# A change to a kernel

A Trainium2 kernel in Tile for eight cores. Each change is traced through the code before it is run; then its result is given, and at the end why.

## The inputs

From the reference program:

~~~python
kernel_name = 'mk_prb_d1_jaxref_r8_bd8a87'
~~~

The reference program's inputs, by name, type and shape, before any split over the cores:

~~~text
L0_attn_x: bfloat16 [8, 512, 128]
L0_attn_W1q: bfloat16 [128, 128]
L0_attn_b1q: bfloat16 [128]
L0_attn_W2q: bfloat16 [128, 128]
L0_attn_b2q: bfloat16 [128]
L0_attn_W1k: bfloat16 [128, 128]
L0_attn_b1k: bfloat16 [128]
L0_attn_W2k: bfloat16 [128, 128]
L0_attn_b2k: bfloat16 [128]
L0_attn_W1v: bfloat16 [128, 128]
L0_attn_b1v: bfloat16 [128]
L0_attn_W2v: bfloat16 [128, 128]
L0_attn_b2v: bfloat16 [128]
L0_attn_ln_w: bfloat16 [128]
L0_attn_ln_b: bfloat16 [128]
L0_ffn_Ws1: bfloat16 [128, 512]
L0_ffn_bs1: bfloat16 [512]
L0_ffn_Ws2: bfloat16 [256, 128]
L0_ffn_bs2: bfloat16 [128]
L0_ffn_We1: bfloat16 [12, 128, 768]
L0_ffn_be1: bfloat16 [12, 768]
L0_ffn_We2: bfloat16 [12, 384, 128]
L0_ffn_be2: bfloat16 [12, 128]
L0_ffn_Wr: bfloat16 [128, 12]
L0_ffn_br: bfloat16 [12]
~~~

## The kernel

This version passes the check below. Parts that the changes do not touch are left out, as marked.

~~~python
import numpy as np
import concourse.bass as bass
import concourse.replica_groups as rg
from concourse import mybir
from concourse.ap import dram_disjoint_views
from concourse.libnrt import PhysicalAddress
BF = mybir.dt.bfloat16
F32 = mybir.dt.float32
AF = mybir.ActivationFunctionType
OP = mybir.AluOpType
ET = mybir.EngineType
E = 12
C = 128
TAU = 1.5
SCALE = float(1.0 / np.sqrt(np.float32(128 * 256)))
WIN = ((0, 48), (0, 96), (32, 128), (80, 128))
REACH = ((0, 1), (1, 2, 0), (2, 1, 3), (3, 2))
X = 32
def input_shard_spec():
    return {"L0_attn_x": (("core_a", "core_b", "hbm"), None, None)}
def _rank_phys(arm, r):
    return rg.logical_to_physical_core_id(arm.logical - arm.logical % 8 + r, arm.node_id_4)
def kernel(tc, ins, outs):
    nc = tc.nc
    out = outs[0]
    A = {k[len("L0_attn_"):]: v for k, v in ins.items() if k.startswith("L0_attn_")}
    Fn = {k[len("L0_ffn_"):]: v for k, v in ins.items() if k.startswith("L0_ffn_")}
    v, s, g, t_, sy = nc.vector, nc.scalar, nc.gpsimd, nc.tensor, nc.sync
    with (
        tc.sbuf_pool(name="const", bufs=1) as cp,
        tc.sbuf_pool(name="work", bufs=1) as wp,
        tc.sbuf_pool(name="rot", bufs=3) as rp,
        tc.psum_pool(name="ps", bufs=1) as pp,
    ):
        banks = [k % 6 for k in range(12)] + [1, 3, 0, 4, 5, 1, 0, 2, 3, 1, 2, 3, 0, 5, 1, 2, 3, 4, 5, 1, 2, 3, 1, 0, 5, 3, 4, 1, 2, 0, 5, 4, 3, 0, 2, 1, 3, 2, 5, 3, 4, 5, 2, 1, 0, 3, 2, 5, 3, 1]
        taken = []
        def pt(name, shape=(128, 512), dt=F32):
            k = len(taken)
            taken.append(name)
            return pp.tile(list(shape), dt, name=name, tag="bank%d" % (banks[k] if k < len(banks) else k % 6), bufs=1)
        ordered = tc.manual_schedule(engines={ET.PE, ET.Activation, ET.DVE, ET.Pool, ET.SP})
        ordered.__enter__()
        x = cp.tile([128, 4, 128], BF, name="x")
        sy.dma_start(out=x[:].rearrange("p (u j) d -> p u j d", j=2), in_=A["x"][0].rearrange("(u p j) d -> p u j d", p=128, j=2))
        be1 = cp.tile([128, 768], BF, name="be1")
        rows = cp.tile([128, 128], BF, name="rows")
        onesb = cp.tile([128, 128], BF, name="onesb")
        mhalf = cp.tile([128, 4], F32, name="mhalf")
        nones = cp.tile([128, 128], BF, name="nones")
        P1 = wp.tile([128, 6, 128, 2], BF, name="P1")
        P2 = wp.tile([128, 6, 128, 2], BF, name="P2")
        P03 = wp.tile([128, 6, 128, 2], BF, name="P03")
        P = (P03, P1, P2, P03)
# ... lines 54 to 59 left out
        Px = wp.tile([128, 2, 128], BF, name="Px")
        ax = wp.tile([128, 3, 128], BF, name="ax")
        offs = cp.tile([128, 5, E], BF, name="offs")
        thr = cp.tile([128, 9], F32, name="thr")
        BD = cp.tile([128, 4, 128], BF, name="BD")
        wcat = cp.tile([128, 4, 32], BF, name="wcat")
# ... lines 66 to 68 left out
        warm = cp.tile([128, 4], F32, name="warm")
        s.activation(out=warm[:], in_=mhalf[:], func=AF.Gelu)
        s.activation(out=be1[:].rearrange("p (a b) -> p a b", b=128), in_=zero.to_broadcast([128, 6, 128]), func=AF.Copy, scale=0.0)
        R = {n: k for k, n in enumerate(("b1v", "b1q", "b1k", "b2q", "b2k", "b2v", "bs1"))}
        def load_row(eng, n, src):
            k = src[:].shape[0] // 128
            r = R[n]
            eng.dma_start(out=rows[r:r + k, :], in_=src[:].rearrange("(r p) -> r p", p=128))
        Wr = cp.tile([128, E], BF, name="Wr")
        br = cp.tile([128, E], BF, name="br")
        W = {n: cp.tile([128, 128], BF, name=n) for n in ("W1q", "W1k", "W1v", "W2q", "W2k", "W2v")}
# ... lines 80 to 90 left out
        Ws1 = cp.tile([128, 2, 2, 128], BF, name="Ws1")
        sy.dma_start(out=Ws1[:], in_=Fn["Ws1"][:, :].rearrange("d (k j p) -> d k j p", k=2, j=2))
        W1 = cp.tile([128, E, 2, 128, 3], BF, name="W1")
        W2 = cp.tile([128, E, 3, 128], BF, name="W2")
        Ws2 = cp.tile([128, 2, 128], BF, name="Ws2")
        lnw = cp.tile([128, 128], BF, name="lnw")
        def load_w1(a, b):
            sy.dma_start(out=W1[:, a:b], in_=Fn["We1"][a:b].rearrange("e d (k p j) -> d e k p j", k=2, j=3))
        def load_w2(a, b):
            sy.dma_start(out=W2[:, a:b], in_=Fn["We2"][a:b].rearrange("e (p j) d -> p e j d", j=3))
# ... lines 101 to 111 left out
        W1x = cp.tile([128, 2, 128, 3], BF, name="W1x")
        W2x = cp.tile([128, 3, 128], BF, name="W2x")
        idx = wp.tile([128, 8], mybir.dt.uint32, name="idx")
        ident = cp.tile([128, 128], BF, name="ident")
        g.affine_select(out=ident[:], in_=onesb[:], pattern=[[-1, 128]], compare_op=OP.is_equal, fill=0.0, base=0, channel_multiplier=1)
        mle = cp.tile([128, 128], BF, name="mle")
# ... lines 118 to 120 left out
        own = cp.tile([128, 128], BF, name="own")
        v.scalar_tensor_tensor(out=own[:], in0=ident[:], scalar=129.0, in1=mle[:], op0=OP.mult, op1=OP.subtract)
        cen = cp.tile([128, 128], BF, name="cen")
        v.scalar_tensor_tensor(out=cen[:], in0=onesb[:], scalar=-1.0 / 128, in1=ident[:], op0=OP.mult, op1=OP.add)
        dummy = pt("dummy")
        def spin(n):
            for _ in range(n):
                t_.matmul(dummy[:], lhsT=onesb[:], rhs=nones[:].unsqueeze(1).to_broadcast([128, 4, 128]), start=True, stop=True)
        spin(4)
        smp = pt("smp")
        t_.matmul(smp[:, 0:E], lhsT=cen[:], rhs=Wr[:], start=True, stop=True)
        whl = wp.tile([128, 2, E], BF, name="whl")
        s.copy(out=whl[:, 0, :], in_=smp[:, 0:E])
        xTp = pt("xTp", shape=(128, 4, 128), dt=BF)
        for t in range(4):
            t_.transpose(xTp[:, t, :], x[:, t, :], ident[:])
        xT = wp.tile([128, 512], BF, name="xT")
# ... lines 138 to 144 left out
        acc = [pp.tile([128, 2, 128], F32, name="acc%d" % u, tag="acc", bufs=2) for u in range(2)]
        for u in range(2):
            t_.matmul(acc[u][:], lhsT=ident[:], rhs=x[:, 2 * u:2 * u + 2, :], start=True, stop=False)
        spin(1)
        st1 = wp.tile([128, 4, 6], F32, name="st1")
        mv1 = wp.tile([128, 4, 2], F32, name="mv1")
        ve1 = wp.tile([128, 4], F32, name="ve1")
        rstd1 = wp.tile([128, 4], F32, name="rstd1")
        bve = wp.tile([128, 4, E], F32, name="bve")
        def stats_of(u):
            for t in (2 * u, 2 * u + 1):
                v.bn_stats(out=st1[:, t, :], in_=x[:, t, :])
            for t in (2 * u, 2 * u + 1):
                v.bn_aggr(out=mv1[:, t, :], in_=st1[:, t, :])
            hs = slice(2 * u, 2 * u + 2)
            v.tensor_scalar(out=ve1[:, hs], in0=mv1[:, hs, 1], scalar1=1e-5, scalar2=None, op0=OP.add)
            g.tensor_tensor(out=rstd1[:, hs], in0=ve1[:, hs], in1=mhalf[:, hs], op=OP.pow)
        def bve_of(u):
            hs = slice(2 * u, 2 * u + 2)
            v.tensor_tensor(out=bve[:, hs], in0=ve1[:, hs].unsqueeze(2).to_broadcast([128, 2, E]), in1=br[:].unsqueeze(1).to_broadcast([128, 2, E]), op=OP.mult)
# ... lines 165 to 172 left out
        iotaT = cp.tile([128, 512], BF, name="iotaT")
        g.iota(iotaT[:], pattern=[[1, 512]], base=-256, channel_multiplier=0, allow_small_or_imprecise_dtypes=True)
        cat = cp.tile([128, 4, E, 2], BF, name="cat")
        g.iota(cat[:, :, :, 0:1], pattern=[[128, 4], [0, E], [0, 1]], base=-256, channel_multiplier=1, allow_small_or_imprecise_dtypes=True)
        pcol = cp.tile([128, 1], F32, name="pcol")
        g.iota(pcol[:], pattern=[[0, 1]], base=0, channel_multiplier=1, allow_small_or_imprecise_dtypes=True)
        g.tensor_scalar(out=offs[:, 4, :], in0=iotaT[:, 256:256 + E], scalar1=1.0 / 2048, scalar2=None, op0=OP.mult)
        lgp = [pt("lgp%d" % u, shape=(128, 2, E)) for u in range(2)]
# ... lines 181 to 184 left out
        cmpv = cp.tile([128, 2, 128, 2], BF, name="cmpv")
        nmr1 = wp.tile([128, 4], F32, name="nmr1")
        brs = wp.tile([128, 4, E], F32, name="brs")
        z = wp.tile([128, 4, E], F32, name="z")
        m8 = wp.tile([128, 4, 8], F32, name="m8")
        top = wp.tile([128, 4, 2, E], BF, name="top")
        rk = wp.tile([128, 4, E], BF, name="rk")
        dn = wp.tile([128, 2, E], F32, name="dn")
        xn = wp.tile([128, 4, 128], BF, name="xn")
        xnT = wp.tile([128, 512], BF, name="xnT")
        xnTp = [pt("xnTp%d" % u, shape=(128, 2, 128), dt=BF) for u in range(2)]
        M = top[:, :, 1, :]
        def brs_of(u):
            hs = slice(2 * u, 2 * u + 2)
            v.tensor_tensor(out=brs[:, hs], in0=bve[:, hs], in1=rstd1[:, hs].unsqueeze(2).to_broadcast([128, 2, E]), op=OP.mult)
        def nmr_of(u):
            hs = slice(2 * u, 2 * u + 2)
            v.scalar_tensor_tensor(out=nmr1[:, hs], in0=mv1[:, hs, 0], scalar=-1.0, in1=rstd1[:, hs], op0=OP.mult, op1=OP.mult)
        def z_of(u):
            hs = slice(2 * u, 2 * u + 2)
            v.tensor_tensor(out=z[:, hs], in0=lgp[u][:], in1=brs[:, hs], op=OP.add)
        def max_of(u):
            for t in (2 * u, 2 * u + 1):
                v.max(out=m8[:, t, :], in_=z[:, t, :])
        def top_of(u):
            hs = slice(2 * u, 2 * u + 2)
            v.tensor_tensor(out=top[:, hs], in0=z[:, hs].unsqueeze(2).to_broadcast([128, 2, 2, E]), in1=m8[:, hs, 0:2].unsqueeze(3).to_broadcast([128, 2, 2, E]), op=OP.is_ge)
        def xn_of(t):
            s.activation(out=xn[:, t, :], in_=x[:, t, :], func=AF.Identity, bias=nmr1[:, t:t + 1], scale=rstd1[:, t:t + 1])
        def xn_transpose(t):
            t_.transpose(xnTp[t // 2][:, t % 2, :], xn[:, t, :], ident[:])
        def xnT_evac(u):
            s.copy(out=xnT[:, 256 * u:256 * u + 256], in_=xnTp[u][:].rearrange("p t c -> p (t c)"))
        def build_p(t):
            a, b = WIN[t]
            v.tensor_tensor(
                out=P[t][:, :, a:b, :],
                in0=rk[:, t, :].rearrange("p (g e) -> p g e", e=2).unsqueeze(2).to_broadcast([128, 6, b - a, 2]),
                in1=cmpv[:, t // 2, a:b, :].unsqueeze(1).to_broadcast([128, 6, b - a, 2]),
                op=OP.is_equal,
            )
# ... lines 226 to 240 left out
        xn_transpose(0)
        t_.matmul(cda[:], lhsT=own[:], rhs=M[:, 0:2], start=True, stop=False)
        t_.matmul(cda[:, 1], lhsT=nones[:], rhs=M[:, 0], start=False, stop=True)
        xn_transpose(1)
        spin(1)
# ... lines 246 to 250 left out
        cdb = pt("cdb", shape=(128, 2, E))
        t_.matmul(cdb[:], lhsT=own[:], rhs=M[:, 2:4], start=True, stop=False)
        t_.matmul(cdb[:, 0], lhsT=nones[:], rhs=M[:, 3], start=False, stop=True)
        dnp = pt("dnp", shape=(128, 2, E))
        t_.matmul(dnp[:], lhsT=own[:], rhs=M[:, 2:4], start=True, stop=False)
        t_.matmul(dnp[:, 0], lhsT=nones[:], rhs=M[:, 3], start=False, stop=False)
        for k in range(2):
            t_.matmul(dnp[:], lhsT=nones[:], rhs=M[:, k].unsqueeze(1).to_broadcast([128, 2, E]), start=False, stop=k == 1)
        xn_transpose(3)
        cnt = pt("cnt", shape=(128, 5, E))
        t_.matmul(cnt[:], lhsT=onesb[:], rhs=offs[:], start=True, stop=False)
        t_.matmul(cnt[:, 0:2], lhsT=onesb[:], rhs=M[:, 0].unsqueeze(1).to_broadcast([128, 2, E]), start=False, stop=False)
        t_.matmul(cnt[:, 2:4], lhsT=onesb[:], rhs=M[:, 3].unsqueeze(1).to_broadcast([128, 2, E]), start=False, stop=False)
# ... lines 264 to 273 left out
        dz = wp.tile([128, 4], F32, name="dz")
        g.tensor_tensor(out=dz[:], in0=m8[:, :, 0], in1=m8[:, :, 1], op=OP.subtract)
        dr = wp.tile([128, 4], F32, name="dr")
        g.tensor_tensor(out=dr[:], in0=dz[:], in1=rstd1[:], op=OP.mult)
        msk = cp.tile([128, 2, 2, 128], BF, name="msk")
        g.tensor_copy(out=msk[:, 0], in_=mle[:].unsqueeze(1).to_broadcast([128, 2, 128]))
        g.tensor_tensor(out=msk[:, 1, 0, :], in0=mle[:], in1=ident[:], op=OP.subtract)
        th = wp.tile([128, 4], F32, name="th")
        s.activation(out=th[:], in_=dr[:], func=AF.Tanh, scale=0.5 / TAU)
        cnts = wp.tile([128, 5, E], F32, name="cnts")
        s.copy(out=cnts[:], in_=cnt[:])
        btp = pt("btp", shape=(128, 16), dt=BF)
        t_.transpose(btp[:], rows[0:16, :], ident[0:16, 0:16])
        bcol = wp.tile([128, 16], F32, name="bcol")
        s.copy(out=bcol[:], in_=btp[:])
        becol = wp.tile([128, 6, E], F32, name="becol")
        w2 = wp.tile([128, 4], F32, name="w2")
        g.tensor_scalar(out=w2[:], in0=th[:], scalar1=-0.5, scalar2=0.5, op0=OP.mult, op1=OP.add)
        e1t = wp.tile([128, 4, E], F32, name="e1t")
        g.tensor_tensor(out=e1t[:], in0=top[:, :, 0, :], in1=th[:].unsqueeze(2).to_broadcast([128, 4, E]), op=OP.mult)
        mw = wp.tile([128, 4, E], F32, name="mw")
# ... lines 295 to 298 left out
        b2vb = wp.tile([128, 1], BF, name="b2vb")
        g.tensor_copy(out=b2vb[:], in_=bcol[:, R["b2v"]:R["b2v"] + 1])
        bqs = wp.tile([128, 1], F32, name="bqs")
        g.tensor_scalar(out=bqs[:], in0=bcol[:, R["b2q"]:R["b2q"] + 1], scalar1=SCALE, scalar2=None, op0=OP.mult)
        g.tensor_copy(out=msk[:, 1, 1, :], in_=mle[:])
        def bc(n, k=0):
            return bcol[:, R[n] + k:R[n] + k + 1]
        hps, hT = {}, {}
        bep = {}
        def be_columns():
            bep[0] = pt("bep", shape=(128, 6, E))
            b1 = be1[:].rearrange("e (k p j) -> e k p j", k=2, j=3)
            for k in range(2):
                for j in range(3):
                    t_.matmul(bep[0][:, 3 * k + j, :], lhsT=b1[:, k, :, j], rhs=ident[:, 0:E], start=True, stop=True)
        def be_evac():
            s.copy(out=becol[:], in_=bep[0][:])
        def hid(n):
            hps[n] = pt("h" + n)
            hid_half(n, 0)
        def hid_half(n, u):
            t_.matmul(hps[n][:, 256 * u:256 * u + 256], lhsT=W["W1" + n][:], rhs=xnT[:, 256 * u:256 * u + 256], start=True, stop=True)
        def hid_gelu(n):
            hT[n] = wp.tile([128, 512], BF, name="hT" + n)
            s.activation(out=hT[n][:], in_=hps[n][:], func=AF.Gelu, bias=bc("b1" + n))
        xg = wp.tile([128, E, C], BF, name="xg")
        xgp = {}
        def gather(ch, ts):
            if ch not in xgp:
                xgp[ch] = pt("xgp%d" % ch, shape=(128, 6, 32, 2))
            need = REACH[ch]
            for t in ts:
                a, b = max(WIN[t][0], 32 * ch), min(WIN[t][1], 32 * ch + 32)
                o = xgp[ch][:, :, a - 32 * ch:b - 32 * ch, :]
                t_.matmul(o, lhsT=xn[:, t, :], rhs=P[t][:, :, a:b, :], start=t == need[0], stop=t == need[-1])
        def copy(eng, o, i):
            (eng.copy if eng is s else eng.tensor_copy)(out=o, in_=i)
        def gather_evac(ch, eng):
            copy(eng, xg[:, :, 32 * ch:32 * ch + 32].rearrange("p (g e) c -> p g c e", e=2), xgp[ch][:])
        wTb = {}
        wT = wp.tile([128, 128], BF, name="wT")
        def w_transpose():
            wTb[0] = pt("wTp", shape=(128, 128), dt=BF)
            t_.transpose(wTb[0][:], wcat[:].rearrange("p t e -> p (t e)"), ident[:])
        def w_evac(eng):
            copy(eng, wT[:], wTb[0][:])
        def acc_bias():
            for u in range(2):
                t_.matmul(acc[u][:], lhsT=wT[:], rhs=BD[:, 2 * u:2 * u + 2, :], start=False, stop=False)
        qT = wp.tile([128, 512], BF, name="qT")
        kT = wp.tile([128, 512], BF, name="kT")
        vv = wp.tile([128, 4, 128], BF, name="vv")
        qkv = {}
        cenb = {}
        W2vT = wp.tile([128, 128], BF, name="W2vT")
        W2vc = wp.tile([128, 128], BF, name="W2vc")
        def wv_transpose():
            cenb[0] = pt("wvT", shape=(128, 128), dt=BF)
            t_.transpose(cenb[0][:], W["W2v"][:], ident[:])
        def wv_tevac(eng):
            copy(eng, W2vT[:], cenb[0][:])
        def wv_center():
            cenb[1] = pt("wvc", shape=(128, 128))
            t_.matmul(cenb[1][:], lhsT=W2vT[:], rhs=cen[:], start=True, stop=True)
        def wv_evac(eng):
            copy(eng, W2vc[:], cenb[1][:])
        def v_mm():
            vps = qkv["v"] = pt("vps")
            t_.matmul(vps[:], lhsT=b2vb[:].to_broadcast([128, 128]), rhs=cen[:].unsqueeze(1).to_broadcast([128, 4, 128]), start=True, stop=False)
            for t in range(4):
                t_.matmul(vps[:, t * 128:(t + 1) * 128], lhsT=hT["v"][:, t * 128:(t + 1) * 128], rhs=W2vc[:], start=False, stop=t == 3)
        def v_evac(eng):
            copy(eng, vv[:].rearrange("p t d -> p (t d)"), qkv["v"][:])
        def qk_mm(n):
            qkv[n] = pt(n + "ps")
            t_.matmul(qkv[n][:], lhsT=W["W2" + n][:], rhs=hT[n][:], start=True, stop=True)
        def q_evac(eng):
            if eng is s:
                s.activation(out=qT[:], in_=qkv["q"][:], func=AF.Identity, bias=bqs[:], scale=SCALE)
            else:
                v.tensor_scalar(out=qT[:], in0=qkv["q"][:], scalar1=SCALE, scalar2=bqs[:], op0=OP.mult, op1=OP.add)
        def k_evac(eng):
            if eng is s:
                s.activation(out=kT[:], in_=qkv["k"][:], func=AF.Identity, bias=bc("b2k"))
            else:
                v.tensor_scalar(out=kT[:], in0=qkv["k"][:], scalar1=bc("b2k"), scalar2=None, op0=OP.add)
        tkb = {}
        def slots(es):
            if not tkb:
                tkb[0] = pt("tkp", shape=(128, E, 2, 2))
            for e in es:
                o = tkb[0][:, e]
                for t in (1, 2):
                    t_.matmul(o, lhsT=P[t][:, e // 2, :, e % 2], rhs=cat[:, t, e, :].unsqueeze(1).to_broadcast([128, 2, 2]), start=t == 1, stop=False)
                t_.matmul(o, lhsT=P03[:, e // 2, :, e % 2], rhs=cat[:, 0::3, e, :], start=False, stop=True)
        def slots_evac(h, eng):
            ps = slice(64 * h, 64 * h + 64)
            copy(eng, tk[ps], tkb[0][ps, :, h, :])
        tk = wp.tile([128, E, 2], F32, name="tk")
        hg, ha, gg, ac, y, PT = {}, {}, {}, {}, {}, {}
        def Hg(e):
            hg[e] = pt("hg", shape=(128, 3, C))
            for j in range(3):
                t_.matmul(hg[e][:, j, :], lhsT=W1[:, e, 1, :, j], rhs=xg[:, e, :], start=True, stop=True)
        def Ha(e):
            ha[e] = pt("ha", shape=(128, 4, C))
            for j in range(3):
                t_.matmul(ha[e][:, j, :], lhsT=W1[:, e, 0, :, j], rhs=xg[:, e, :], start=True, stop=True)
        def G(e, j):
            if e not in gg:
                gg[e] = rp.tile([128, 3, C], BF, name="gg", bufs=4)
            s.activation(out=gg[e][:, j, :], in_=hg[e][:, j, :], func=AF.Gelu, bias=becol[:, 3 + j, e:e + 1])
        def Mu(e, j):
            if e not in ac:
                ac[e] = rp.tile([128, 3, C], BF, name="ac", bufs=4)
            v.scalar_tensor_tensor(out=ac[e][:, j, :], in0=ha[e][:, j, :], scalar=becol[:, j, e:e + 1], in1=gg[e][:, j, :], op0=OP.add, op1=OP.mult)
        def Y(e):
            yp = ha[e][:, 3, :]
            for j in range(3):
                t_.matmul(yp, lhsT=ac[e][:, j, :], rhs=W2[:, e, j, :], start=j == 0, stop=j == 2)
        def weigh(eng, o, i, w):
            if eng is s:
                s.activation(out=o, in_=i, func=AF.Copy, scale=w)
            else:
                v.tensor_scalar(out=o, in0=i, scalar1=w, scalar2=None, op0=OP.mult)
        def Ye(e, eng):
            y[e] = wp.tile([128, 128], BF, name="y%d" % e)
            weigh(eng, y[e][:], ha[e][:, 3, :], tk[:, e, 1:2])
        def T(e, eng):
            PT[e] = wp.tile([128, 512], BF, name="PT%d" % e)
            eng.tensor_scalar(out=PT[e][:], in0=iotaT[:], scalar1=tk[:, e, 0:1], scalar2=None, op0=OP.is_equal)
        def Co(e, u, stop):
            for j in range(2):
                t = 2 * u + j
                t_.matmul(acc[u][:, j, :], lhsT=PT[e][:, t * 128:(t + 1) * 128], rhs=y[e][:], start=False, stop=stop and j == 1)
        ST, scp = {}, {}
        def score(j):
            n = 512 - 256 * (j // 2)
            scp[j] = pt("sc%d" % j)
            t_.matmul(scp[j][:, 0:n], lhsT=kT[:, j * 128:(j + 1) * 128], rhs=qT[:, 512 - n:], start=True, stop=True)
        def score_mask(j):
            ST[j] = wp.tile([128, 512 - 256 * (j // 2)], BF, name="ST%d" % j)
            v.tensor_tensor(out=ST[j][:, 0:256], in0=scp[j][:, 0:256], in1=msk[:, j % 2].rearrange("p a b -> p (a b)"), op=OP.mult)
        def score_rest(j, eng):
            copy(eng, ST[j][:, 256:512], scp[j][:, 256:512])
        sq2 = wp.tile([128, 128], BF, name="sq2")
        ss2 = wp.tile([128, 4], F32, name="ss2")
        ve2 = wp.tile([128, 4], F32, name="ve2")
        ow = wp.tile([128, 4, 128], BF, name="ow")
        on = wp.tile([128, 4, 128], BF, name="on")
        rstd2 = wp.tile([128, 4], F32, name="rstd2")
        ops = {}
        def attend():
            ops[0] = pt("ops")
            for i in range(4):
                js = range(2) if i < 2 else range(4)
                for j in js:
                    o = (i - 2 * (j // 2)) * 128
                    t_.matmul(ops[0][:, i * 128:(i + 1) * 128], lhsT=ST[j][:, o:o + 128], rhs=vv[:, j, :], start=j == 0, stop=j == js[-1])
        def ln2_square(t, eng):
            i = ops[0][:, t * 128:(t + 1) * 128]
            s.activation(out=sq2[:], in_=i, func=AF.Square, accum_out=ss2[:, t:t + 1])
        def ln2_rstd():
            g.tensor_scalar(out=ve2[:], in0=ss2[:], scalar1=1.0 / 128, scalar2=1e-5, op0=OP.mult, op1=OP.add)
            g.tensor_tensor(out=rstd2[:], in0=ve2[:], in1=mhalf[:], op=OP.pow)
        def ln2_norm(t, eng):
            weigh(eng, on[:, t, :], ops[0][:, t * 128:(t + 1) * 128], rstd2[:, t:t + 1])
        def ln2_weigh(u):
            hs = slice(2 * u, 2 * u + 2)
            g.tensor_tensor(out=ow[:, hs], in0=on[:, hs], in1=lnw[:].unsqueeze(1).to_broadcast([128, 2, 128]), op=OP.mult)
        def ln2_add(u):
            t_.matmul(acc[u][:], lhsT=ident[:], rhs=ow[:, 2 * u:2 * u + 2], start=False, stop=False)
        xp = {}
        mm = wp.tile([128, 16], F32, name="mm")
        over = wp.tile([128, 9], F32, name="over")
        flag = wp.tile([128, 1], F32, name="flag")
        idxf = wp.tile([128, 1], F32, name="idxf")
        oh = wp.tile([128, E], BF, name="oh")
        eqx = wp.tile([128, 1], BF, name="eqx")
        moh = wp.tile([128, 2, E], BF, name="moh")
        zz = wp.tile([128, 2, 3, E], F32, name="zz")
        rw = wp.tile([128, 2, 3], BF, name="rw")
        xgx = wp.tile([128, X], BF, name="xgx")
        tkx = wp.tile([128, 2], F32, name="tkx")
        gx = wp.tile([128, 3, X], BF, name="gx")
        yx = wp.tile([128, 128], BF, name="yx")
        PTx = wp.tile([128, 512], BF, name="PTx")
        def fullest(k):
            if k == 0:
                v.max(out=mm[:, 0:8], in_=cnts[:, 4])
            if k == 1:
                v.max_index(out=idx[:], in_max=mm[:, 0:8], in_values=cnts[:, 4])
            if k == 2:
                v.max(out=mm[:, 8:16], in_=cnts[:, 0:4].rearrange("p a e -> p (a e)"))
            if k == 3:
                v.scalar_tensor_tensor(out=over[:], in0=mm[:, 0:9], scalar=1.0, in1=thr[:], op0=OP.mult, op1=OP.is_gt, accum_out=flag[:])
        def x_load():
            reg = nc.values_load(idx[0:1, 0:1], engines=[ET.SP], min_val=0, max_val=E - 1)
            sy.dma_start(out=W1x[:], in_=Fn["We1"][bass.ds(reg, 1)].rearrange("e d (k p j) -> d (e k) p j", k=2, j=3))
            sy.dma_start(out=W2x[:], in_=Fn["We2"][bass.ds(reg, 1)].rearrange("e (p j) d -> p (e j) d", j=3))
        def x_pick():
            g.tensor_copy(out=idxf[:], in_=idx[:, 0:1])
            g.tensor_scalar(out=oh[:], in0=iotaT[:, 256:256 + E], scalar1=idxf[:], scalar2=None, op0=OP.is_equal)
            g.tensor_tensor(out=moh[:], in0=M[:, 2:4], in1=oh[:].unsqueeze(1).to_broadcast([128, 2, E]), op=OP.mult)
            g.tensor_scalar(out=eqx[:], in0=pcol[:], scalar1=idxf[:], scalar2=None, op0=OP.is_equal)
            for t in range(2):
                g.tensor_tensor(out=zz[:, t, 0:2], in0=cat[:, 2 + t].rearrange("p e k -> p k e"), in1=oh[:].unsqueeze(1).to_broadcast([128, 2, E]), op=OP.mult)
        def x_place(k):
            if k == 0:
                v.scalar_tensor_tensor(out=zz[:, :, 2], in0=dn[:], scalar=1.0, in1=moh[:], op0=OP.subtract, op1=OP.mult)
            if k == 1:
                with nc.allow_low_precision("one term of each sum is not 0"):
                    v.tensor_reduce(out=rw[:], in_=zz[:], axis=mybir.AxisListType.X, op=OP.add)
            if k == 2:
                v.tensor_tensor(out=Px[:, :, 0:X], in0=iotaT[:, 256 - X:256].unsqueeze(1).to_broadcast([128, 2, X]), in1=rw[:, :, 2].unsqueeze(2).to_broadcast([128, 2, X]), op=OP.is_equal)
        def x_gather():
            b = xp["g"] = pt("xpg", shape=(128, X + 2))
            for t in range(2):
                t_.matmul(b[:, 0:X], lhsT=xn[:, 2 + t, :], rhs=Px[:, t, 0:X], start=t == 0, stop=t == 1)
            for t in range(2):
                t_.matmul(b[:, X:X + 2], lhsT=Px[:, t, :], rhs=rw[:, t, 0:2], start=t == 0, stop=t == 1)
        def x_evac(eng):
            copy(eng, xgx[:], xp["g"][:, 0:X])
            copy(eng, tkx[:], xp["g"][:, X:X + 2])
        def x_hid():
            b = xp["h"] = pt("xph", shape=(128, 6 * X + 128))
            for k in (1, 0):
                for j in range(3):
                    o = b[:, (3 * k + j) * X:(3 * k + j + 1) * X]
                    t_.matmul(o, lhsT=be1[:].rearrange("e (k p j) -> e k p j", k=2, j=3)[:, k, :, j], rhs=eqx[:].to_broadcast([128, X]), start=True, stop=False)
                    t_.matmul(o, lhsT=W1x[:, k, :, j], rhs=xgx[:], start=False, stop=True)
        def x_gelu():
            s.activation(out=gx[:].rearrange("p j c -> p (j c)"), in_=xp["h"][:, 3 * X:6 * X], func=AF.Gelu)
        def x_mul():
            v.tensor_tensor(out=ax[:, :, 0:X], in0=xp["h"][:, 0:3 * X].rearrange("p (j c) -> p j c", j=3), in1=gx[:], op=OP.mult)
        def x_out():
            o = xp["h"][:, 6 * X:]
            for j in range(3):
                t_.matmul(o, lhsT=ax[:, j, :], rhs=W2x[:, j, :], start=j == 0, stop=j == 2)
        def x_yevac(eng):
            weigh(eng, yx[:], xp["h"][:, 6 * X:], tkx[:, 1:2])
        def x_T(eng):
            eng.tensor_scalar(out=PTx[:], in0=iotaT[:], scalar1=tkx[:, 0:1], scalar2=None, op0=OP.is_equal)
        def x_co(u, stop):
            for j in range(2):
                t = 2 * u + j
                t_.matmul(acc[u][:, j, :], lhsT=PTx[:, t * 128:(t + 1) * 128], rhs=yx[:], start=False, stop=stop and j == 1)
        def spill(tail):
            fl = nc.values_load(flag[0:1, 0:1].bitcast(mybir.dt.int32), engines=[ET.PE, ET.Activation, ET.DVE], min_val=0, max_val=2 ** 31 - 1, skip_runtime_bounds_check_because="only compared with 0")
            with tc.If(fl > 0, preferred_fallthrough_block=False) as cmp:
                rest = wp.tile([128, 4, E], F32, name="rest")
                inx = wp.tile([128, 2, 2], F32, name="inx")
                for t, (a, b) in enumerate(WIN):
                    v.tensor_scalar(out=rest[:, t], in0=rk[:, t], scalar1=float(129 - b if t < 2 else a + 1), scalar2=None, op0=OP.is_lt)
                v.tensor_tensor(out=rest[:], in0=rest[:], in1=M, op=OP.mult)
                v.tensor_scalar(out=inx[:, 0], in0=rw[:, :, 2], scalar1=-0.5, scalar2=None, op0=OP.is_lt)
                v.tensor_scalar(out=inx[:, 1], in0=rw[:, :, 2], scalar1=-0.5 - X, scalar2=None, op0=OP.is_gt)
                v.tensor_tensor(out=inx[:, 0], in0=inx[:, 0], in1=inx[:, 1], op=OP.mult)
                ohx = wp.tile([128, 2, E], F32, name="ohx")
                v.tensor_tensor(out=ohx[:], in0=oh[:].unsqueeze(1).to_broadcast([128, 2, E]), in1=inx[:, 0].unsqueeze(2).to_broadcast([128, 2, E]), op=OP.mult)
                v.tensor_tensor(out=rest[:, 2:4], in0=rest[:, 2:4], in1=ohx[:], op=OP.subtract)
                v.tensor_tensor(out=rest[:], in0=rest[:], in1=cat[:, :, :, 1], op=OP.mult)
                fg = wp.tile([128, 512], BF, name="fg")
                fa = wp.tile([128, 3, 512], BF, name="fa")
                fy = wp.tile([128, 4, 128], BF, name="fy")
                for e in range(E):
                    for j in range(3):
                        pg, pa = pt("fpg"), pt("fpa")
                        t_.matmul(pg[:], lhsT=W1[:, e, 1, :, j], rhs=xnT[:], start=True, stop=True)
                        t_.matmul(pa[:], lhsT=W1[:, e, 0, :, j], rhs=xnT[:], start=True, stop=True)
                        s.activation(out=fg[:], in_=pg[:], func=AF.Gelu, bias=becol[:, 3 + j, e:e + 1])
                        v.scalar_tensor_tensor(out=fa[:, j], in0=pa[:], scalar=becol[:, j, e:e + 1], in1=fg[:], op0=OP.add, op1=OP.mult)
                    py = pt("fpy", shape=(128, 4, 128))
                    for t in range(4):
                        for j in range(3):
                            t_.matmul(py[:, t], lhsT=fa[:, j, t * 128:(t + 1) * 128], rhs=W2[:, e, j, :], start=j == 0, stop=j == 2)
                    v.tensor_tensor(out=fy[:], in0=py[:], in1=rest[:, :, e].unsqueeze(2).to_broadcast([128, 4, 128]), op=OP.mult)
                    for u in range(2):
                        t_.matmul(acc[u][:], lhsT=ident[:], rhs=fy[:, 2 * u:2 * u + 2], start=False, stop=False)
                tail()
            with cmp.Else():
                tail()
        shp, sa, sg = {}, {}, {}
        def sh(j, k):
            shp[j, k] = pt("sh%d%d" % (j, k))
            t_.matmul(shp[j, k][:], lhsT=Ws1[:, k, j, :], rhs=xnT[:], start=True, stop=True)
        def sh_gelu(j):
            sg[j] = wp.tile([128, 512], BF, name="sg%d" % j)
            s.activation(out=sg[j][:], in_=shp[j, 1][:], func=AF.Gelu, bias=bc("bs1", 2 + j))
        def sh_mul(j):
            sa[j] = wp.tile([128, 512], BF, name="sa%d" % j)
            v.scalar_tensor_tensor(out=sa[j][:], in0=shp[j, 0][:], scalar=bc("bs1", j), in1=sg[j][:], op0=OP.add, op1=OP.mult)
        def sh_add(j, u):
            for t in (2 * u, 2 * u + 1):
                t_.matmul(acc[u][:, t - 2 * u, :], lhsT=sa[j][:, t * 128:(t + 1) * 128], rhs=Ws2[:, j, :], start=False, stop=False)
        res = [wp.tile([128, 2, 128], BF, name="res%d" % u) for u in range(2)]
        wv_transpose()
        hid("q")
        hid("k")
        hid_half("k", 1)
        wv_tevac(s)
        hid_half("q", 1)
        hid("v")
        hid_gelu("k")
        gather(0, (0, 1))
        sh(0, 1)
        hid_gelu("q")
        hid_half("v", 1)
        gather(2, (2,))
        qk_mm("k")
        sh_gelu(0)
        fullest(0)
        gather(2, (1,))
        fullest(2)
        fullest(1)
        x_load()
        qk_mm("q")
        k_evac(v)
        gather_evac(0, s)
        x_pick()
        gather(2, (3,))
        slots(range(2))
        slots(range(2, E))
        q_evac(s)
        fullest(3)
        gather_evac(2, v)
        hid_gelu("v")
        wv_center()
        score(0)
        slots_evac(0, v)
        wv_evac(v)
        sh(1, 0)
        slots_evac(1, s)
        score_mask(0)
        sh(1, 1)
        T(0, g)
        v_mm()
        T(1, v)
        score_rest(0, s)
        T(10, v)
        sh_gelu(1)
        x_place(0)
        score(2)
        T(4, v)
        gather(3, (3,))
        gather(3, (2,))
        x_place(1)
        v_evac(s)
        score_mask(2)
        score(1)
        gather(1, (1,))
        x_place(2)
        T(7, g)
        gather_evac(3, s)
        sh_mul(1)
        gather(1, (2,))
        x_gather()
        gather(1, (0,))
        sh(0, 0)
        x_evac(s)
        score_mask(1)
        w_transpose()
        gather_evac(1, s)
        sh_add(1, 1)
        sh_add(1, 0)
        sh_mul(0)
        be_columns()
        w_evac(s)
        score(3)
        score_rest(1, s)
        Hg(1)
        T(6, g)
        Ha(1)
        be_evac()
        score_mask(3)
        G(1, 0)
        Hg(5)
        Ha(5)
        T(9, v)
        G(1, 1)
        Hg(3)
        Mu(1, 0)
        G(1, 2)
        Hg(4)
        Mu(1, 1)
        G(5, 0)
        sh_add(0, 0)
        sh_add(0, 1)
        G(5, 1)
        Mu(1, 2)
        Ha(4)
        T(5, g)
        G(5, 2)
        Mu(5, 0)
        Y(1)
        G(3, 0)
        Mu(5, 1)
        Ha(3)
        G(4, 0)
        Mu(5, 2)
        G(4, 1)
        Ye(1, v)
        Y(5)
        G(4, 2)
        Mu(4, 0)
        Hg(8)
        G(3, 1)
        Mu(3, 0)
        Co(1, 0, False)
        T(2, g)
        G(3, 2)
        Ha(8)
        Ye(5, v)
        Co(1, 1, False)
        G(8, 0)
        Mu(3, 1)
        Hg(0)
        G(8, 1)
        Mu(4, 1)
        Co(5, 0, False)
        G(8, 2)
        Ha(0)
        Mu(4, 2)
        Co(5, 1, False)
        G(0, 0)
        Mu(3, 2)
        Hg(6)
        G(0, 1)
        Y(4)
        Mu(8, 2)
        x_T(g)
        G(0, 2)
        Y(3)
        Mu(8, 1)
        G(6, 0)
        acc_bias()
        Ye(4, v)
        G(6, 1)
        Hg(11)
        Ye(3, v)
        G(6, 2)
        Co(4, 0, False)
        Mu(0, 1)
        Co(4, 1, False)
        G(11, 0)
        Hg(10)
        Mu(0, 2)
        G(11, 1)
        Ha(10)
        Mu(0, 0)
        attend()
        T(8, g)
        G(10, 0)
        Mu(8, 0)
        G(10, 1)
        Mu(10, 0)
        G(10, 2)
        Mu(10, 1)
        G(11, 2)
        Y(0)
        Ha(11)
        Mu(10, 2)
        ln2_square(2, s)
        Y(8)
        Ye(0, v)
        ln2_square(1, s)
        Hg(7)
        Mu(11, 2)
        T(3, g)
        Y(10)
        Ye(8, s)
        Ha(7)
        Mu(11, 1)
        ln2_square(0, s)
        Co(0, 0, False)
        Ye(10, v)
        Co(8, 0, False)
        G(7, 0)
        Ha(6)
        Mu(11, 0)
        G(7, 1)
        Co(0, 1, False)
        Co(10, 1, False)
        Mu(7, 0)
        ln2_square(3, s)
        Co(10, 0, False)
        Y(11)
        Mu(6, 2)
        G(7, 2)
        Hg(2)
        ln2_rstd()
        Mu(7, 1)
        Co(8, 1, False)
        Ye(11, s)
        Ha(2)
        Mu(7, 2)
        G(2, 0)
        Co(3, 0, False)
        Mu(6, 1)
        x_hid()
        G(2, 1)
        Mu(6, 0)
        G(2, 2)
        Y(7)
        Mu(2, 0)
        Co(3, 1, False)
        x_gelu()
        Y(6)
        T(11, g)
        Mu(2, 1)
        Ye(7, s)
        Hg(9)
        x_mul()
        Ye(6, s)
        Mu(2, 2)
        Ha(9)
        G(9, 0)
        Co(7, 1, False)
        ln2_norm(0, v)
        Co(6, 1, False)
        G(9, 1)
        Co(7, 0, False)
        Mu(9, 0)
        G(9, 2)
        x_out()
        Mu(9, 1)
        Y(2)
        ln2_norm(1, s)
        Co(6, 0, False)
        Mu(9, 2)
        ln2_norm(2, s)
        Co(11, 0, False)
        ln2_weigh(0)
        Co(11, 1, False)
        x_yevac(v)
        ln2_norm(3, s)
        Y(9)
        Ye(2, v)
        x_co(1, False)
        ln2_weigh(1)
        x_co(0, False)
        Ye(9, v)
        Co(2, 0, False)
        Co(2, 1, False)
        ln2_add(1)
        def tail():
            Co(9, 0, True)
            v.tensor_tensor(out=res[0][:], in0=acc[0][:], in1=ow[:, 0:2], op=OP.add)
            Co(9, 1, True)
            s.copy(out=res[1][:], in_=acc[1][:])
        spill(tail)
        ordered.__exit__(None, None, None)
        every = [wp.tile([128, 8, 2, 128], BF, name="every%d" % u) for u in range(2)]
        views = dram_disjoint_views(out[:, :, :], 6)
        ov = [w.rearrange("r (u p j) d -> p r u j d", p=128, j=2) for w in views]
        with tc.collective(replica_groups=[list(range(8))], shared_outs=[w[:] for w in every], sems=4) as cc:
            for arm in tc.SwitchCoreId([ET.Pool, ET.SP]):
                me = arm.logical % 8
                if me:
                    dst = _rank_phys(arm, 0)
                    pa = PhysicalAddress.from_phys(dst, node_id=arm.pa.node_id)
                    mask = rg.get_dma_mask_from_physical(arm.pa.phys, dst)
                    for u in range(2):
                        for h in range(2):
                            ps = slice(64 * h, 64 * h + 64)
# ... lines 864 to 875 left out
~~~

## The check

Each version is built for the chip and then run in the instruction-level simulator with its race detector on. The run must end, and the outputs must be finite and agree with the reference within bounds. A version can fail by a data race, a semaphore race, a deadlock, NaN or inf, wrong values, a read of memory that it has not written, or a refusal by the build. The simulator fills memory that was never written with NaN and refuses most reads of bytes that still belong to an earlier tile. Tile gives a tile its slot at its first write; tiles of one tag take their slots in the order in which the code first writes them, while other ready work may be reordered; a deadlock over slots is found when the kernel is built. The race detector takes semaphore waits and drains, with what follows from them, as order. Queue order serves between TensorE's matmuls and transposes, except in the row-tile case below; on another engine it does not order a compute instruction's write after an earlier compute instruction's read, whatever the distance. It also counts as data races, when nothing orders them, two engines on one PSUM bank and 32-partition quadrant, reads included; two matmuls from different row tiles of one tiling mode into one bank and quadrant; and two Pool instructions in which different Q7 cores both read or both write the same 16 partitions, the cores being counted from each operand's start partition. A wait on an engine's compute instruction covers its earlier compute instructions. Most reads of SBUF or PSUM bytes last written under another tensor's name are refused, padding included.

## Change 1, to the kernel above

~~~diff
--- before.py
+++ after.py
@@ -29,10 +29,9 @@
     with (
         tc.sbuf_pool(name="const", bufs=1) as cp,
         tc.sbuf_pool(name="work", bufs=1) as wp,
-        tc.sbuf_pool(name="rot", bufs=3) as rp,
         tc.psum_pool(name="ps", bufs=1) as pp,
     ):
-        banks = [k % 6 for k in range(12)] + [1, 3, 0, 4, 5, 1, 0, 2, 3, 1, 2, 3, 0, 5, 1, 2, 3, 4, 5, 1, 2, 3, 1, 0, 5, 3, 4, 1, 2, 0, 5, 4, 3, 0, 2, 1, 3, 2, 5, 3, 4, 5, 2, 1, 0, 3, 2, 5, 3, 1]
+        banks = [k % 6 for k in range(12)] + [1, 3, 0, 4, 5, 1, 3, 2, 0, 3, 5, 4, 2, 5, 3, 0, 4, 2, 0, 3, 1, 4, 2, 5, 0, 3, 2, 4, 0, 3, 2, 4, 0, 5, 1, 4, 0, 3, 2, 4, 5, 2, 0, 3, 2, 4, 3, 5, 4, 0]
         taken = []
         def pt(name, shape=(128, 512), dt=F32):
             k = len(taken)
@@ -406,11 +405,11 @@
                 t_.matmul(ha[e][:, j, :], lhsT=W1[:, e, 0, :, j], rhs=xg[:, e, :], start=True, stop=True)
         def G(e, j):
             if e not in gg:
-                gg[e] = rp.tile([128, 3, C], BF, name="gg", bufs=4)
+                gg[e] = wp.tile([128, 3, C], BF, name="gg%d" % e)
             s.activation(out=gg[e][:, j, :], in_=hg[e][:, j, :], func=AF.Gelu, bias=becol[:, 3 + j, e:e + 1])
         def Mu(e, j):
             if e not in ac:
-                ac[e] = rp.tile([128, 3, C], BF, name="ac", bufs=4)
+                ac[e] = wp.tile([128, 3, C], BF, name="ac%d" % e)
             v.scalar_tensor_tensor(out=ac[e][:, j, :], in0=ha[e][:, j, :], scalar=becol[:, j, e:e + 1], in1=gg[e][:, j, :], op0=OP.add, op1=OP.mult)
         def Y(e):
             yp = ha[e][:, 3, :]
@@ -543,8 +542,9 @@
             for j in range(2):
                 t = 2 * u + j
                 t_.matmul(acc[u][:, j, :], lhsT=PTx[:, t * 128:(t + 1) * 128], rhs=yx[:], start=False, stop=stop and j == 1)
-        def spill(tail):
-            fl = nc.values_load(flag[0:1, 0:1].bitcast(mybir.dt.int32), engines=[ET.PE, ET.Activation, ET.DVE], min_val=0, max_val=2 ** 31 - 1, skip_runtime_bounds_check_because="only compared with 0")
+        def spill_flag():
+            return nc.values_load(flag[0:1, 0:1].bitcast(mybir.dt.int32), engines=[ET.PE, ET.Activation, ET.DVE], min_val=0, max_val=2 ** 31 - 1, skip_runtime_bounds_check_because="only compared with 0")
+        def spill(fl, tail):
             with tc.If(fl > 0, preferred_fallthrough_block=False) as cmp:
                 rest = wp.tile([128, 4, E], F32, name="rest")
                 inx = wp.tile([128, 2, 2], F32, name="inx")
@@ -593,260 +593,261 @@
                 t_.matmul(acc[u][:, t - 2 * u, :], lhsT=sa[j][:, t * 128:(t + 1) * 128], rhs=Ws2[:, j, :], start=False, stop=False)
         res = [wp.tile([128, 2, 128], BF, name="res%d" % u) for u in range(2)]
         wv_transpose()
-        hid("q")
         hid("k")
+        hid("v")
         hid_half("k", 1)
         wv_tevac(s)
-        hid_half("q", 1)
-        hid("v")
+        hid_half("v", 1)
+        hid("q")
         hid_gelu("k")
         gather(0, (0, 1))
-        sh(0, 1)
+        gather(1, (1,))
+        hid_gelu("v")
+        hid_half("q", 1)
+        qk_mm("k")
+        sh(1, 1)
         hid_gelu("q")
-        hid_half("v", 1)
-        gather(2, (2,))
-        qk_mm("k")
-        sh_gelu(0)
         fullest(0)
-        gather(2, (1,))
+        gather(1, (2,))
         fullest(2)
+        k_evac(v)
+        slots(range(2))
+        gather(1, (0,))
+        slots(range(2, E))
+        gather_evac(0, s)
+        sh_gelu(1)
         fullest(1)
         x_load()
+        gather_evac(1, v)
+        x_pick()
+        w_transpose()
+        be_columns()
+        fullest(3)
+        slots_evac(0, s)
+        sh(0, 1)
+        slots_evac(1, s)
+        w_evac(s)
+        gather(3, (3,))
+        be_evac()
+        T(0, v)
+        gather(3, (2,))
+        sh_gelu(0)
+        T(2, v)
+        wv_center()
+        sh(0, 0)
+        T(5, v)
+        gather(2, (2,))
+        gather_evac(3, s)
+        T(4, g)
+        T(6, v)
+        gather(2, (1,))
+        x_place(0)
+        gather(2, (3,))
+        sh_mul(0)
         qk_mm("q")
-        k_evac(v)
-        gather_evac(0, s)
-        x_pick()
-        gather(2, (3,))
-        slots(range(2))
-        slots(range(2, E))
+        gather_evac(2, s)
+        sh(1, 0)
         q_evac(s)
-        fullest(3)
-        gather_evac(2, v)
-        hid_gelu("v")
-        wv_center()
+        x_place(1)
+        Hg(3)
+        sh_mul(1)
+        Hg(2)
+        T(3, g)
+        sh_add(0, 0)
+        G(3, 0)
+        Ha(3)
+        G(3, 1)
+        x_place(2)
         score(0)
-        slots_evac(0, v)
         wv_evac(v)
-        sh(1, 0)
-        slots_evac(1, s)
+        G(3, 2)
+        score(3)
+        Mu(3, 0)
+        sh_add(1, 1)
+        G(2, 0)
+        score(1)
         score_mask(0)
-        sh(1, 1)
-        T(0, g)
+        G(2, 1)
+        Hg(5)
+        score_mask(3)
+        G(2, 2)
+        sh_add(0, 1)
+        sh_add(1, 0)
+        T(10, g)
+        G(5, 0)
+        score_rest(0, v)
+        score(2)
+        G(5, 1)
+        Hg(6)
+        Mu(3, 2)
+        G(5, 2)
         v_mm()
-        T(1, v)
-        score_rest(0, s)
-        T(10, v)
-        sh_gelu(1)
-        x_place(0)
-        score(2)
-        T(4, v)
-        gather(3, (3,))
-        gather(3, (2,))
-        x_place(1)
-        v_evac(s)
         score_mask(2)
-        score(1)
-        gather(1, (1,))
-        x_place(2)
+        G(6, 0)
+        Mu(3, 1)
+        G(6, 1)
+        Hg(1)
+        score_mask(1)
+        Ha(1)
+        G(6, 2)
+        Y(3)
+        G(1, 0)
+        T(9, g)
+        v_evac(v)
+        Ha(2)
+        G(1, 1)
+        G(1, 2)
+        Mu(2, 2)
+        score_rest(1, s)
+        Hg(4)
+        Mu(2, 0)
+        Hg(9)
+        Ye(3, s)
+        Mu(1, 0)
+        Ha(4)
+        G(4, 0)
+        Mu(1, 1)
+        Co(3, 1, False)
+        G(9, 0)
+        T(1, g)
+        attend()
+        Mu(4, 0)
+        G(9, 1)
+        Mu(1, 2)
+        G(4, 1)
+        Mu(2, 1)
+        G(4, 2)
+        Co(3, 0, False)
+        Mu(4, 1)
+        G(9, 2)
+        Y(1)
+        Hg(8)
+        Mu(4, 2)
+        ln2_square(1, s)
+        Y(2)
+        Ye(1, v)
+        ln2_square(0, s)
         T(7, g)
-        gather_evac(3, s)
-        sh_mul(1)
-        gather(1, (2,))
-        x_gather()
-        gather(1, (0,))
-        sh(0, 0)
-        x_evac(s)
-        score_mask(1)
-        w_transpose()
-        gather_evac(1, s)
-        sh_add(1, 1)
-        sh_add(1, 0)
-        sh_mul(0)
-        be_columns()
-        w_evac(s)
-        score(3)
-        score_rest(1, s)
-        Hg(1)
-        T(6, g)
-        Ha(1)
-        be_evac()
-        score_mask(3)
-        G(1, 0)
-        Hg(5)
+        Ha(9)
+        Y(4)
+        Ye(2, v)
+        ln2_square(3, s)
+        Co(1, 0, False)
+        Mu(9, 1)
+        G(8, 0)
+        Ha(8)
+        Mu(9, 2)
+        Co(2, 1, False)
+        G(8, 1)
+        Hg(11)
+        Mu(9, 0)
+        G(8, 2)
+        acc_bias()
+        Ye(4, s)
+        Mu(8, 1)
+        Co(2, 0, False)
+        Ha(11)
+        G(11, 0)
+        Mu(8, 2)
+        T(8, g)
+        Y(9)
+        G(11, 1)
+        Mu(8, 0)
+        Co(4, 1, False)
+        Co(4, 0, False)
+        G(11, 2)
+        Mu(11, 0)
         Ha(5)
-        T(9, v)
-        G(1, 1)
-        Hg(3)
-        Mu(1, 0)
-        G(1, 2)
-        Hg(4)
-        Mu(1, 1)
-        G(5, 0)
-        sh_add(0, 0)
-        sh_add(0, 1)
-        G(5, 1)
-        Mu(1, 2)
-        Ha(4)
-        T(5, g)
-        G(5, 2)
-        Mu(5, 0)
-        Y(1)
-        G(3, 0)
-        Mu(5, 1)
-        Ha(3)
-        G(4, 0)
-        Mu(5, 2)
-        G(4, 1)
-        Ye(1, v)
-        Y(5)
-        G(4, 2)
-        Mu(4, 0)
-        Hg(8)
-        G(3, 1)
-        Mu(3, 0)
-        Co(1, 0, False)
-        T(2, g)
-        G(3, 2)
-        Ha(8)
-        Ye(5, v)
-        Co(1, 1, False)
-        G(8, 0)
-        Mu(3, 1)
-        Hg(0)
-        G(8, 1)
-        Mu(4, 1)
-        Co(5, 0, False)
-        G(8, 2)
-        Ha(0)
-        Mu(4, 2)
-        Co(5, 1, False)
-        G(0, 0)
-        Mu(3, 2)
-        Hg(6)
-        G(0, 1)
-        Y(4)
-        Mu(8, 2)
-        x_T(g)
-        G(0, 2)
-        Y(3)
-        Mu(8, 1)
-        G(6, 0)
-        acc_bias()
-        Ye(4, v)
-        G(6, 1)
-        Hg(11)
-        Ye(3, v)
-        G(6, 2)
-        Co(4, 0, False)
-        Mu(0, 1)
-        Co(4, 1, False)
-        G(11, 0)
-        Hg(10)
-        Mu(0, 2)
-        G(11, 1)
-        Ha(10)
-        Mu(0, 0)
-        attend()
-        T(8, g)
-        G(10, 0)
-        Mu(8, 0)
-        G(10, 1)
-        Mu(10, 0)
-        G(10, 2)
-        Mu(10, 1)
-        G(11, 2)
-        Y(0)
-        Ha(11)
-        Mu(10, 2)
+        Ye(9, s)
+        Mu(11, 1)
+        Y(8)
         ln2_square(2, s)
-        Y(8)
-        Ye(0, v)
-        ln2_square(1, s)
         Hg(7)
         Mu(11, 2)
-        T(3, g)
+        Co(9, 1, False)
+        Ye(8, s)
+        Mu(5, 2)
+        Co(9, 0, False)
+        Ha(7)
+        G(7, 0)
+        ln2_rstd()
+        Mu(5, 0)
+        Y(11)
+        G(7, 1)
+        Mu(5, 1)
+        fl = spill_flag()
+        Co(8, 0, False)
+        Co(8, 1, False)
+        G(7, 2)
+        Mu(7, 0)
+        x_gather()
+        Co(1, 1, False)
+        Ye(11, s)
+        Y(5)
+        Mu(7, 1)
+        x_evac(s)
+        Ha(6)
+        Mu(7, 2)
+        Hg(10)
+        Ye(5, s)
+        T(11, g)
+        Mu(6, 1)
+        Ha(10)
+        G(10, 0)
+        Y(7)
+        Mu(6, 0)
+        Co(5, 0, False)
+        G(10, 1)
+        Mu(6, 2)
+        x_hid()
+        G(10, 2)
+        Mu(10, 0)
+        Co(5, 1, False)
+        Ye(7, s)
+        Y(6)
+        Mu(10, 1)
+        Hg(0)
+        x_gelu()
+        Mu(10, 2)
+        x_T(g)
+        Ha(0)
+        Ye(6, s)
+        ln2_norm(0, v)
+        Co(11, 1, False)
+        G(0, 0)
+        Co(11, 0, False)
+        x_mul()
+        Co(6, 1, False)
+        G(0, 1)
+        Co(6, 0, False)
+        Mu(0, 0)
+        Co(7, 0, False)
+        G(0, 2)
+        x_out()
+        Mu(0, 1)
+        ln2_norm(1, s)
+        Co(7, 1, False)
         Y(10)
-        Ye(8, s)
-        Ha(7)
-        Mu(11, 1)
-        ln2_square(0, s)
-        Co(0, 0, False)
-        Ye(10, v)
-        Co(8, 0, False)
-        G(7, 0)
-        Ha(6)
-        Mu(11, 0)
-        G(7, 1)
-        Co(0, 1, False)
-        Co(10, 1, False)
-        Mu(7, 0)
-        ln2_square(3, s)
-        Co(10, 0, False)
-        Y(11)
-        Mu(6, 2)
-        G(7, 2)
-        Hg(2)
-        ln2_rstd()
-        Mu(7, 1)
-        Co(8, 1, False)
-        Ye(11, s)
-        Ha(2)
-        Mu(7, 2)
-        G(2, 0)
-        Co(3, 0, False)
-        Mu(6, 1)
-        x_hid()
-        G(2, 1)
-        Mu(6, 0)
-        G(2, 2)
-        Y(7)
-        Mu(2, 0)
-        Co(3, 1, False)
-        x_gelu()
-        Y(6)
-        T(11, g)
-        Mu(2, 1)
-        Ye(7, s)
-        Hg(9)
-        x_mul()
-        Ye(6, s)
-        Mu(2, 2)
-        Ha(9)
-        G(9, 0)
-        Co(7, 1, False)
-        ln2_norm(0, v)
-        Co(6, 1, False)
-        G(9, 1)
-        Co(7, 0, False)
-        Mu(9, 0)
-        G(9, 2)
-        x_out()
-        Mu(9, 1)
-        Y(2)
-        ln2_norm(1, s)
-        Co(6, 0, False)
-        Mu(9, 2)
+        Mu(0, 2)
         ln2_norm(2, s)
-        Co(11, 0, False)
-        ln2_weigh(0)
-        Co(11, 1, False)
         x_yevac(v)
         ln2_norm(3, s)
-        Y(9)
-        Ye(2, v)
+        ln2_weigh(0)
+        Y(0)
+        Ye(10, v)
+        x_co(0, False)
         x_co(1, False)
+        Ye(0, v)
         ln2_weigh(1)
-        x_co(0, False)
-        Ye(9, v)
-        Co(2, 0, False)
-        Co(2, 1, False)
+        Co(10, 1, False)
+        Co(10, 0, False)
         ln2_add(1)
         def tail():
-            Co(9, 0, True)
+            Co(0, 0, True)
             v.tensor_tensor(out=res[0][:], in0=acc[0][:], in1=ow[:, 0:2], op=OP.add)
-            Co(9, 1, True)
+            Co(0, 1, True)
             s.copy(out=res[1][:], in_=acc[1][:])
-        spill(tail)
+        spill(fl, tail)
         ordered.__exit__(None, None, None)
         every = [wp.tile([128, 8, 2, 128], BF, name="every%d" % u) for u in range(2)]
         views = dram_disjoint_views(out[:, :, :], 6)
~~~

### Trace

1. The diff, hunk by hunk.
 - Pool `rp` goes; `banks` keeps its 12-entry head and gets a new 50-entry tail, which sets the PSUM bank tags.
 - `gg` and `ac` become one `wp` tile per expert, [128, 3, 128] bf16, in place of four rotating buffers each.
 - `spill` splits into `spill_flag`, which loads registers on PE, Activation and DVE, and `spill(fl, tail)`.
 - The main sequence is reordered: the q/k/v chain, gathers, slots, scores, expert order, engine choices, and a tail ending on expert 0.

2. Pool removal and space. The printed uses of `rp` were only `gg` and `ac`. Each tile is 768 bytes per partition, so 2·4·768 = 6144 becomes 2·12·768 = 18432, growth of 12 KiB. The large printed tiles (W1 18432, PT 12288, W2 9216, P 9216, every 8192) leave the whole well under the 208 KiB that the Trainium skill's SBUF page calls usable. Space closes, and reuse of a rotating slot disappears as a question.

3. Where does the tail of `banks` begin? The printed head calls are dummy, smp, xTp, lgp0, lgp1, xnTp0, xnTp1, cda (its `pt` unprinted), cdb, dnp, cnt, btp: 12. The old tail agrees: wvT 1, hq 3, hk 0, hv 4, xgp0 5, sh01 1 after `wv_tevac`.

4. Could a new tile reach a bank before the code has issued the old tile's last reader? That could be a deadlock under the manual order. First trips: wvT 1, hk 3, hv 0, hq 4, xgp0 5, xgp1 1 (after `wv_tevac(s)`), kps 3 (after `hid_gelu("k")`), sh11 2, tkp 0 (after `hid_gelu("v")`), wTp 3 (after `k_evac(v)`), bep 5 (after `gather_evac(0, s)`), sh01 4 (after `hid_gelu("q")`), xgp3 2 (after `sh_gelu(1)`), wvc 5 (after `be_evac()`), sh00 3 (after `w_evac(s)`), xgp2 0 (after both `slots_evac`), qps 4 (after `sh_gelu(0)`), sh10 2 (after `gather_evac(3, s)`). All close.

5. Middle trips: Hg3 0 (xgp2 evacuated), Hg2 3 (`sh_mul(0)`), Ha3 1 (`gather_evac(1, v)`), sc0 4 (`q_evac`), sc3 2 (`sh_mul(1)`), sc1 5 (`wv_evac(v)`), Hg5 0 (`G(3, 2)`), sc2 3 (`G(2, 2)`), Hg6 2 (`score_mask(3)`), vps 4 (`score_rest(0, v)`), Hg1 0 (`G(5, 2)`), Ha1 3 (`score_mask(2)`; score 2 has 256 columns), Ha2 2 (`G(6, 2)`), Hg4 4 (`v_evac`), Hg9 0 (`G(1, 2)`), Ha4 5 (`score_rest(1, s)`), ops 1 (`Ye(3, s)`). Each named reader stands above its successor's first write.

6. Last trips: Hg8 4 (`G(4, 2)`), Ha9 0 (`G(9, 2)`), Ha8 3 (`Ye(1, v)`), Hg11 2 (`Ye(2, v)`), Ha11 4 (`G(8, 2)`), Ha5 5 (`Ye(4, s)`), Hg7 2 (`G(11, 2)`), Ha7 0 (`Ye(9, s)`), xpg 3 (`Ye(8, s)`), Ha6 2 (`G(7, 2)`), Hg10 4 (`Ye(11, s)`), Ha10 3 (`x_evac(s)`), xph 5 (`Ye(5, s)`), Hg0 4 (`G(10, 2)`), Ha0 0 (`Ye(7, s)`). That makes 50. The spill branch starts at k = 62, bank 2, after `Ye(6, s)`; its bank 1 follows the four `ln2_norm` reads of ops. No early claim is found.

7. Does a reordered reader precede its writer? K chain: `hid_half("k", 1)`, `hid_gelu("k")`, `qk_mm("k")`, `k_evac(v)`. V: both halves, gelu, `wv_center`, `wv_evac(v)`, `v_mm`, `v_evac(v)`, then `attend`. Q: `hid_half("q", 1)` stands above `hid_gelu("q")`, and `q_evac(s)` above `score(0)`. Four masks and two rests precede `attend`. `becol` is filled by `be_evac` before `G(3, 0)`, and `tk` by both halves before `T(0, v)`.

8. Expert sweep: every `Mu(e, j)` follows `Ha(e)` and `G(e, j)`. `Y(3)` follows Mu 0, 2, 1; `Y(9)` follows 1, 2, 0; `Y(5)` follows 2, 0, 1; `Y(0)` follows 0, 1, 2. The other eight also have all three. Twelve T and twelve Ye occur, and each Co(e, u) occurs once, with `Co(1, 1, False)` late and expert 0 in `tail`. T(11, g) stands above `Co(11, 1, False)`, and T(8, g) above `Co(8, 0, False)`. No term is lost or doubled.

9. Accumulation. The Trainium skill's PSUM page says `first_mm` clears a whole bank's bits for the written quadrants. The gathers now run 1, 2, 0 for chunk 1 and 2, 1, 3 for chunk 2, matching `REACH`; the start matmul covers all 32 columns (WIN[1] is 0–96, WIN[2] is 32–128). Between them only other banks are written. In tkp each expert's group closes before the next starts. `acc` keeps its opening start, everything later being `start=False`; `sh_add` has all four pairs, and `acc_bias`, `x_co` and `ln2_add(1)` occur.

10. The overflow expert: `fullest` 0, 2, 1 precede `x_load` and `x_pick`, and 0 and 2 suffice for `fullest(3)`. `x_place` 0, 1, 2 precede `x_gather`; `x_evac` precedes `x_hid` and `x_T(g)`. gelu, mul, out and yevac then follow in order, before `x_co`.

11. Can the early flag load be stale? `flag` is written only by `fullest(3)`, long before `fl = spill_flag()`. The three engines load it under Tile's dependencies; `x_load` already makes a register load mid-stream. The branch consumes `fl` unchanged.

12. Engine legality and PSUM sharing. `gather_evac(1, v)`, `score_rest(0, v)` and `v_evac(v)` copy PSUM to SBUF on VectorE, with one PSUM input. Pool's T calls touch SBUF only. ops is read by `ln2_norm(0, v)` and by ScalarE in one bank; Tile orders same-bank pairs within a tensor. `ln2_rstd` follows squares 1, 0, 3, 2, and both `ln2_weigh` calls follow their norms.

13. The forecast is a pass. The riskiest new access is ops taking bank 1 from Ha3 while expert 3's output is read; `Ye(3, s)` issued above `attend()` closes it. What remains is only unprinted text, such as some other use of `rp`.

Verdict before the run: it passes the check (chance of passing: 88 in 100).

### Result

The version passed the check.

## Why change 1 passed

A near version deadlocked:

~~~text
concourse.bass_interp.DeadlockException: Deadlock detected!
Tile gg_651 (needed by I-652, InstActivation from kernel.py::410) is waiting for a slot of tag 'gg' (without tag= or offset=, a tile's tag is its name) of pool 'rot' (bufs=4); all of that tag's slots are held by gg_562, gg_582, gg_602, gg_620.
If the tiles on a line above must be live at the same time, raise bufs= for their tag or give some of them another tag.
Core 0, ins I-657, InstActivation from kernel.py::410 deadlocked waiting for instruction I-652, InstActivation from kernel.py::410 to start in instruction I-657
[cut]
~~~

From that version to this one:

~~~diff
--- before.py
+++ after.py
@@ -30,5 +30,4 @@
         tc.sbuf_pool(name="const", bufs=1) as cp,
         tc.sbuf_pool(name="work", bufs=1) as wp,
-        tc.sbuf_pool(name="rot", bufs=3) as rp,
         tc.psum_pool(name="ps", bufs=1) as pp,
     ):
@@ -407,9 +406,9 @@
         def G(e, j):
             if e not in gg:
-                gg[e] = rp.tile([128, 3, C], BF, name="gg", bufs=4)
+                gg[e] = wp.tile([128, 3, C], BF, name="gg%d" % e)
             s.activation(out=gg[e][:, j, :], in_=hg[e][:, j, :], func=AF.Gelu, bias=becol[:, 3 + j, e:e + 1])
         def Mu(e, j):
             if e not in ac:
-                ac[e] = rp.tile([128, 3, C], BF, name="ac", bufs=4)
+                ac[e] = wp.tile([128, 3, C], BF, name="ac%d" % e)
             v.scalar_tensor_tensor(out=ac[e][:, j, :], in0=ha[e][:, j, :], scalar=becol[:, j, e:e + 1], in1=gg[e][:, j, :], op0=OP.add, op1=OP.mult)
         def Y(e):
@@ -544,6 +543,7 @@
                 t = 2 * u + j
                 t_.matmul(acc[u][:, j, :], lhsT=PTx[:, t * 128:(t + 1) * 128], rhs=yx[:], start=False, stop=stop and j == 1)
-        def spill(tail):
-            fl = nc.values_load(flag[0:1, 0:1].bitcast(mybir.dt.int32), engines=[ET.PE, ET.Activation, ET.DVE], min_val=0, max_val=2 ** 31 - 1, skip_runtime_bounds_check_because="only compared with 0")
+        def spill_flag():
+            return nc.values_load(flag[0:1, 0:1].bitcast(mybir.dt.int32), engines=[ET.PE, ET.Activation, ET.DVE], min_val=0, max_val=2 ** 31 - 1, skip_runtime_bounds_check_because="only compared with 0")
+        def spill(fl, tail):
             with tc.If(fl > 0, preferred_fallthrough_block=False) as cmp:
                 rest = wp.tile([128, 4, E], F32, name="rest")
@@ -776,4 +776,5 @@
         G(7, 1)
         Mu(5, 1)
+        fl = spill_flag()
         Co(8, 0, False)
         Co(8, 1, False)
@@ -847,5 +848,5 @@
             Co(0, 1, True)
             s.copy(out=res[1][:], in_=acc[1][:])
-        spill(tail)
+        spill(fl, tail)
         ordered.__exit__(None, None, None)
         every = [wp.tile([128, 8, 2, 128], BF, name="every%d" % u) for u in range(2)]
~~~

Expert order is where it could break. First `G` writes run 3, 2, 5, 6, 1, 4, and a `gg` tile is needed until its third `Mu`. The near version has only four slots. Before `G(4, 0)` only expert 3's tile is finished (`Mu(3, 1)`); 2, 5, 6 and 1 hold all four. `Mu(1, 2)` and `Mu(2, 1)`, the next releases, stand behind `Mu(4, 0)` on VectorE, and `Mu(4, 0)` reads what `G(4, 0)` writes. `ordered` keeps that order, so the wait closes on itself.

The message names tag 'gg', bufs=4 and four holders for I-652; that I-652 is `G(4, 0)` and I-657 `G(9, 0)` is likely, since the ids are not mapped to experts. In the passing version `gg[e] = wp.tile([128, 3, C], BF, name="gg%d" % e)` gives each expert its own tag, so no `G` waits for a slot. At `G(9, 0)` six tiles (2, 5, 6, 1, 4, 9) are live.

The starting kernel kept four slots safely because its order finishes a tile before the fifth comes: `Mu(1, 2)` stands before `G(8, 0)`, `Mu(5, 2)` before `G(0, 0)`, `Mu(3, 2)` before `G(6, 0)`. The deciding rule, slots per tag, comes from the message. The near build gave no program.

On a chip. No chip run of this version is shown, and a pass in the simulator leaves that open.

The trace in hindsight. The forecast was right. Step 2 decided it with "reuse of a rotating slot disappears as a question", though it did not count how many `gg` tiles the new order keeps live, and step 13 named the reuse of bank 1 by ops as riskiest instead. The 50 bank entries, the 12 head entries and the byte figures (6144, 18432, growth 12 KiB) recount correctly. The pass settles step 13's doubt about another use of `rp` in unprinted text, and shows that space and the PSUM bank order hold in the build and simulator. Step 3 rested on a left-out `pt` call for cda, which the old bank tail supports.

To carry over. When a manually ordered kernel's loop over experts is reordered, count for each rotating tag how many tiles are live at once (first written, last reader still to come), against its bufs.
